# A change to a kernel

A Trainium2 kernel in raw Bass. Each change is traced through the code before it is run; then its result is given, and at the end why.

## The inputs

The reference program's inputs, by name, type and shape:

~~~text
dense_ctx: float32 [1024, 16]
ids: int32 [1024, 50]
tbl_0: float32 [1250, 300]
tbl_1: float32 [1250, 300]
tbl_2: float32 [1250, 300]
tbl_3: float32 [1000, 300]
tbl_4: float32 [1250, 300]
tbl_5: float32 [1250, 300]
tbl_6: float32 [1000, 300]
tbl_7: float32 [12500, 300]
tbl_8: float32 [1000, 300]
tbl_9: float32 [12500, 300]
tbl_10: float32 [1250, 300]
tbl_11: float32 [1000, 300]
tbl_12: float32 [1250, 300]
tbl_13: float32 [1000, 300]
tbl_14: float32 [1250, 300]
tbl_15: float32 [1250, 300]
tbl_16: float32 [1250, 300]
tbl_17: float32 [1000, 300]
tbl_18: float32 [12500, 300]
tbl_19: float32 [12500, 300]
tbl_20: float32 [1250, 300]
tbl_21: float32 [12500, 300]
tbl_22: float32 [1250, 300]
tbl_23: float32 [1250, 300]
tbl_24: float32 [1250, 300]
tbl_25: float32 [12500, 300]
tbl_26: float32 [1250, 300]
tbl_27: float32 [1000, 300]
tbl_28: float32 [1250, 300]
tbl_29: float32 [1250, 300]
tbl_30: float32 [1000, 300]
tbl_31: float32 [1250, 300]
tbl_32: float32 [1000, 300]
tbl_33: float32 [1000, 300]
tbl_34: float32 [1000, 300]
tbl_35: float32 [1000, 300]
tbl_36: float32 [1250, 300]
tbl_37: float32 [1250, 300]
tbl_38: float32 [1250, 300]
tbl_39: float32 [1000, 300]
tbl_40: float32 [1000, 300]
tbl_41: float32 [1000, 300]
tbl_42: float32 [1000, 300]
tbl_43: float32 [1000, 300]
tbl_44: float32 [1000, 300]
tbl_45: float32 [1000, 300]
tbl_46: float32 [1000, 300]
tbl_47: float32 [1000, 300]
tbl_48: float32 [1000, 300]
tbl_49: float32 [1000, 300]
r_label_embedding: float32 [1024, 200, 300]
W_top1: float32 [216, 512]
b_top1: float32 [512]
W_top2: float32 [512, 256]
b_top2: float32 [256]
W_top3: float32 [256, 1]
L0_rec_w1: float32 [300, 8]
L0_rec_b1: float32 [8]
L0_rec_w2: float32 [8, 1]
L0_rec_w3: float32 [300, 8]
L0_rec_b3: float32 [8]
L0_rec_w4: float32 [8, 1]
L0_rec_w5: float32 [600, 300]
L0_rec_b5: float32 [300]
L0_rec_w6: float32 [300, 300]
L0_rec_b6: float32 [300]
L0_rec_w7: float32 [44850, 300]
L0_rec_b7: float32 [300]
L0_rec_w8: float32 [600, 300]
L0_rec_b8: float32 [300]
L0_rec_v: float32 [300, 4]
~~~

## The kernel

This version passes the check below. Parts that the changes do not touch are left out, as marked.

~~~python
import concourse.bass as bass
import numpy as np
from concourse import mybir
BATCH, FEATS, EMB, KEYS = 1024, 50, 300, 200
DENSE, HID1, HID2, RANK, ATT = 16, 512, 256, 4, 8
VOCAB = [1250, 1250, 1250, 1000, 1250, 1250, 1000, 12500, 1000, 12500, 1250, 1000, 1250, 1000, 1250,
         1250, 1250, 1000, 12500, 12500, 1250, 12500, 1250, 1250, 1250, 12500, 1250, 1000, 1250, 1250,
         1000, 1250, 1000, 1000, 1000, 1000, 1250, 1250, 1250, 1000] + [1000] * 10
ROWS = sum(VOCAB)
PAD = float(np.float32(-2 ** 32 + 1))
LEAST = float(np.finfo(np.float32).min)
P = 128
BT = BATCH // P
CH = EMB // 3
HALF = P // 2
XT = FEATS // 2
XW = EMB + 1
PARTS, PSAM = 4, 16
ROUNDS = 6
BLOCK = [0, 5, 9, 13, 17, 21, 25]
NXB = len(BLOCK) - 1
GROUPS, BLK, SUB = 5, 30, 15
WIN = 2 * BLK
LEFT = 11
TILES_C = WIN + LEFT
KT = GROUPS * TILES_C
NPAIR = (KT + 1) // 2
H2W = EMB + 100
NEARBY = 8
ORDER = []
for n_ in range(WIN):
    ORDER.append(("window", n_))
    if n_ % 5 == 4 and n_ // 5 < LEFT:
        ORDER.append(("left", n_ // 5))
JOIN = [0, 125, 224, 316, 390, 511, 601, 685]
END = [j + KT for j in JOIN]
NSTEP = max(END)
FROM = 331
NF, NH = 6, 7
AHEAD = {1: 16, 2: 10, 3: 6, 4: 6}
AHEAD_IN = 5
LEFT_AHEAD = 5
LA = max(AHEAD.values())
NS = 4
WS, HS = 5, 3
GAP = 9
ZK = 5
ZT = KEYS // ZK
ZR = 5
Z_RATE = {4: 2.8, 3: 1.6, 2: 2.4, 1: 1.7, 0: 5.0}
TAIL, TOP = 5, 4
JOINS = [4] + [2] * (BT - 1)
LAST_IN = [j - 1 for j in JOINS]
H_UNITS = 3
FIRST_JOINS, WINS_IN = 2, 3
ATT_STEPS = 13
SWAPS = 3
STAGES, WEIGHED, POOL_FROM = 4, 4, 8
ROWS_FIRST = 22
BESIDE = {2: 32, 3: 37, 4: 31, 5: 30, 6: 22, 7: 18, 8: 20, 9: 24, 10: 19, 11: 17,
          12: 18, 13: 14, 14: 16, 15: 17, 16: 12, 17: 14}
BEGIN = {n_: sum(BESIDE[a] for a in range(2, n_)) for n_ in range(2, 19)}
ACC, ABANK, OUT8, POOLED, MISC = 0, 4, 6, 6, 7
FOLD = 0
def row_of(s, t, e):
    return 64 * t + 32 * s + e
def feature(c, s, t, e):
    return 150 * s + BLK * c + SUB * t + e
def split_index(n):
    s, r = divmod(n, BLK)
    return s, r // SUB, r % SUB
def left_pairs():
    out = [(BLK * s + a, BLK * s + b) for s in range(2) for a in range(BLK) for b in range(a + 1, BLK)]
    out += [(a, BLK + b) for a in range(NEARBY, BLK) for b in range(NEARBY, BLK)]
    return out
def pair_indices():
# ... lines 77 to 80 left out
    for c in range(GROUPS):
        for a, (kind, n) in enumerate(ORDER):
            k = TILES_C * c + a
            if kind == "window":
# ... lines 85 to 87 left out
                ok[k] = True
                if s == 1 and SUB * t + e < NEARBY:
                    ok[k, 4 * BLK:] = False
            else:
                for p, (x, y) in enumerate(pairs[P * n:P * (n + 1)]):
                    i[k, p], j[k, p], ok[k, p] = feature(c, *split_index(x)), feature(c, *split_index(y)), True
    return i, j, ok
def selectors():
    one = np.zeros((P, WIN), np.float32)
    for n in range(WIN):
        r = row_of(*split_index(n))
        one[[r, r + SUB], n] = 1
    both = np.zeros((P, LEFT, 2, P), np.float32)
    for n, (x, y) in enumerate(left_pairs()):
        for a, f in enumerate((x, y)):
            r = row_of(*split_index(f))
            both[[r, r + SUB], n // P, a, n % P] = 1
    return np.concatenate([one, both.reshape(P, -1), np.eye(P, dtype=np.float32)], axis=1)
def active(s):
    return sorted((t for t in range(BT) if JOIN[t] <= s < END[t]), key=lambda t: SLOT[t])
def slots():
    out = {}
    for t in range(BT):
        held = {out[a]: END[a] for a in range(t)}
        free = [b for b in range(NS) if held.get(b, -GAP) + GAP <= JOIN[t]]
        out[t] = min(free, key=lambda b: (held.get(b, -1), b))
    return out
SLOT = slots()
BEFORE = {t: max([a for a in range(t) if SLOT[a] == SLOT[t]], default=None) for t in range(BT)}
OUT_BANK = [OUT8 if t in BEFORE.values() else ACC + SLOT[t] for t in range(BT)]
def runs(s):
    out, n = [], 0
    at = [SLOT[t] for t in active(s)]
    while n < len(at):
        m = n + 1
        while m < len(at) and (m == n + 1 or at[m] - at[m - 1] == at[n + 1] - at[n]):
            m += 1
        step = at[n + 1] - at[n] if m - n > 1 else 1
        out.append((n, slice(at[n], at[m - 1] + 1, step), m - n))
        n = m
    return out
def tile_of(s):
    c, a = divmod(s % KT, TILES_C)
    return c, ORDER[a][0], ORDER[a][1]
def left_count(s):
    full, a = divmod(s, TILES_C)
    return full * LEFT + sum(kind == "left" for kind, _ in ORDER[:a])
def left_step(n):
    full, m = divmod(n, LEFT)
    return full * TILES_C + ORDER.index(("left", m))
FULL_AT, FULL_FREE = [], []
at_, holder_ = 0, [None] * (NF * NS)
for s_ in range(NSTEP):
# ... lines 141 to 146 left out
BUNCH, BUNCH_OF = [], []
for s_ in range(NSTEP):
# ... lines 149 to 152 left out
ISSUE, MADE_AT = [], {}
# ... lines 154 to 159 left out
PAIR_BEGIN = [s for s in range(NSTEP) if s % KT % 2 == 0]
PAIR_END = [min(b + 1, b // KT * KT + KT - 1) for b in PAIR_BEGIN]
SPLIT_PAIRS = [q for q, b in enumerate(PAIR_BEGIN)
               if b >= FROM and len(active(b)) == len(active(PAIR_END[q])) >= NS - 1]
SPLIT_STEP = [False] * NSTEP
for q_ in SPLIT_PAIRS:
    SPLIT_STEP[PAIR_BEGIN[q_]:PAIR_END[q_] + 1] = [True] * (PAIR_END[q_] + 1 - PAIR_BEGIN[q_])
SPLIT_SUM = [sum(SPLIT_STEP[:s_ + 1]) for s_ in range(NSTEP)]
def is_split(s):
    return SPLIT_STEP[s]
def split_steps(s):
    return SPLIT_SUM[s]
def pair_at(s):
    return PAIR_BEGIN.index(s if s in PAIR_BEGIN else s - 1)
def on_pool(r):
    return r % (3 if len(active(PAIR_BEGIN[SPLIT_PAIRS[r]])) == NS else 2) != 0
def low_counts(r):
    n = sum(on_pool(a) for a in range(r + 1))
    return n, r + 1 - n
def plan():
    taken, at = set(), {}
    lefts = {ISSUE[p] - LEFT_AHEAD for p in range(NSTEP) if tile_of(p)[1] == "left"}
    def place(key, s):
        while s in taken or s in lefts:
            s += 1
        taken.add(s)
        at[key] = s
        return s
# ... lines 188 to 203 left out
        assert s + WINS_IN <= ISSUE[JOIN[t]], (t, s, JOIN[t])
    for u in range(FIRST_JOINS, JOINS[0]):
        place(("join", 0, u), 3 * (u - FIRST_JOINS) + 2 - LA)
    for u in range(TAIL - H_UNITS):
        place(("tail", 0, H_UNITS + u), 3 * u)
    dots, fin = {}, {}
    s, t, done, credit = 0, 0, 0, 0.0
    zend = {}
    while t < BT:
        a = len(fin)
        if a < BT and s >= END[a] + 1 and (a == 0 or s > fin[a - 1]) and (
                a == 0 or OUT_BANK[a] != OUT8 or s > zend.get(a - 1, s)):
            fin[a] = place(("fin", a, 0), s) + 2
        if t in fin and s > fin[t]:
            credit = min(credit + Z_RATE[len(active(s + AHEAD[4]))], 8.0)
            n = min(int(credit), KEYS - done)
            credit -= n
            if n:
                dots[s] = (t, done, done + n)
            done += n
            if done == KEYS:
                zend[t] = s
                b = max(s, NSTEP + 3) + 1
                for u in range(TOP):
                    b = place(("top", t, u), b) + 1
                t, done = t + 1, 0
        s += 1
    loops = max([s, *at.values()]) + 1
    return at, split_at, fin, dots, zend, loops
UNIT_AT, HSPLIT_AT, FIN_AT, DOTS, ZEND, LOOPS = plan()
UNITS_OF = {}
for key_, s_ in UNIT_AT.items():
    UNITS_OF.setdefault(s_, []).append(key_)
LEFT_AT = {}
for p_ in range(NSTEP):
    if tile_of(p_)[1] == "left":
        in_ = max([UNIT_AT["join", t_, LAST_IN[t_]] + 1 for t_ in active(p_) if t_ > 0], default=-LA)
        LEFT_AT.setdefault(min(max(ISSUE[p_] - LEFT_AHEAD, in_, -LA), ISSUE[p_]), []).append(p_)
UNIT = {}
for key_ in [("tail", 0, u_) for u_ in range(H_UNITS)] + [("join", 0, u_) for u_ in range(FIRST_JOINS)]:
    UNIT[key_] = len(UNIT)
for s_ in range(-LA, LOOPS):
    for p_ in LEFT_AT.get(s_, ()):
        UNIT["left", p_, 0] = len(UNIT)
    for key_ in UNITS_OF.get(s_, ()):
        UNIT[key_] = len(UNIT)
def window_of(s):
    c, kind, m = tile_of(s)
    return c + GROUPS * split_index(m)[0] if kind == "window" else -1
FIRST_USE = {next(s for s in range(KT) if window_of(s) >= 4 * u_ - GROUPS): u_ for u_ in range(FIRST_JOINS, JOINS[0])}
assert all(UNIT_AT["join", 0, u_] < ISSUE[s_] for s_, u_ in FIRST_USE.items())
CHUNK_AT = {}
for s_, (t_, a_, b_) in DOTS.items():
    for k_ in range(a_, b_):
        if k_ % ZK == ZK - 1:
            CHUNK_AT[t_ * ZT + k_ // ZK] = s_
def beside(s):
    for n in range(2, 18):
        if BEGIN[n] <= s < BEGIN[n] + BESIDE[n]:
            return n, s - BEGIN[n], BESIDE[n]
    return None
def share(total, parts, n):
    return range(total * n // parts, total * (n + 1) // parts)
def block_of(t):
    return max(t - 1, 0) // PARTS
def build(nc, t_table, t_ids, t_offs, t_le, t_w7, t_vi, t_vj, t_att, t_w5, t_w6, t_w8,
          t_wt1, t_bt1, t_wt2, t_bt2, t_wt3, t_dense, t_ident, t_sel, t_mask, t_pick, out):
    f32, f32r, i32 = mybir.dt.float32, mybir.dt.float32r, mybir.dt.int32
    ALU, ACT, AX = mybir.AluOpType, mybir.ActivationFunctionType, mybir.AxisListType
    from contextlib import ExitStack
    ctx = ExitStack()
    with ctx:
        top = 16512
        def sb(name, shape, dt=f32, at=None):
            nonlocal top
            size = 4 * int(np.prod(shape[1:]))
            size = -(-size // 32) * 32
            if at is None:
                at = top
                top += size
            ends[name] = at + size
            return nc.alloc_sbuf_tensor_at(name, shape, dt, offset=at)
        ends = {}
        def sem(name):
            return ctx.enter_context(nc.semaphore(name))
# ... lines 289 to 296 left out
        out8 = sb("out8", [P, BT, EMB])
# ... lines 298 to 318 left out
        le = sb("le", [P, ZR, ZK, EMB], at=ends["w7L"])
# ... lines 320 to 329 left out
        zc = sb("zc", [P, BT, KEYS + DENSE], at=small)
# ... lines 331 to 359 left out
        ps = ctx.enter_context(nc.psum_tensor("ps", [P, 8, 512], f32))
# ... lines 361 to 369 left out
        le_in = [sem(f"le_in{g}") for g in range(ZR)]
# ... lines 371 to 389 left out
        rsum_done = sem("rsum_done")
        q_done = sem("q_done")
        hs_high = sem("hs_high")
        hs_low = sem("hs_low")
        spread_i = sem("spread_i")
        product = sem("product")
        high = sem("high")
        low = sem("low")
        high_w7 = sem("high_w7")
        low_w7_pool = sem("low_w7_pool")
        low_w7_dve = sem("low_w7_dve")
        summed = sem("summed")
        f7_out = sem("f7_out")
        out8_mm = sem("out8_mm")
        zdone = sem("zdone")
        unit_mm = sem("unit_mm")
        unit_ev = sem("unit_ev")
        def cols(n, m):
            return slice(n * P, (n + m) * P)
        def shared(p, n, m):
            at = (p - BUNCH[BUNCH_OF[p]][0]) * len(active(p)) + n
            return slice(at * P, (at + m) * P)
        def ring(p, n, m):
            return slice((FULL_AT[p] + n) * P, (FULL_AT[p] + n + m) * P)
        rows_out = nc.dram_tensor("rows_out", (BT, EMB + P, P), f32).ap()
        block = ctx.enter_context(nc.Block())
        @block.sync
        def _(sp):
            for dst, src in ((ids[:, :], t_ids), (offs[:, :], t_offs), (w2rep[:, :, :], t_att[:, :, 0:P]),
                             (w1row[:, :, :], t_att[:, :, P:P + XW]), (sel[:, :], t_sel), (mask[:, :, :], t_mask),
                             (ident[:, :], t_ident)):
                sp.dma_start(dst, src).then_inc(att_in, 16)
            sp.dma_start(stage[:, :], t_pick).then_inc(stage_in, 16)
            sp.wait_ge(x_in[0][0], 16 * BLOCK[1])
            sp.dma_start(vi, t_vi).then_inc(v_in, 16)
            sp.dma_start(vj, t_vj).then_inc(v_in, 16)
            sp.wait_ge(x_in[0][NXB - 1], 16 * PARTS)
            for dst, src, done in ((w6T, t_w6, fold_in), (w8, t_w8, fold_in), (w5, t_w5, const_in)):
                sp.dma_start(dst[0:CH, :, :], src[0:CH, :, :]).then_inc(done, 16)
                sp.dma_start(dst[CH:CH + 1, :, :], src[CH:CH + 1, :, :]).then_inc(done, 16)
            for dst, src in ((bt1[:, :], t_bt1), (bt2[:, :], t_bt2), (wt3[:, :], t_wt3)):
                sp.dma_start(dst, src).then_inc(const_in, 16)
            def load_w7(n):
                if n >= WS:
                    if n - WS in SPLIT_PAIRS:
                        r = SPLIT_PAIRS.index(n - WS)
                        if on_pool(r):
                            sp.wait_ge(low_w7_pool, low_counts(r)[0])
                        else:
                            sp.wait_ge(low_w7_dve, low_counts(r)[1])
                    else:
                        sp.wait_ge(summed, PAIR_END[n - WS] + 1)
                kp = PAIR_BEGIN[n] % KT // 2
                sp.dma_start(w7[:, n % WS, :, :].rearrange("p k u -> p (k u)"), t_w7[kp, :, :]
                             ).then_inc(w7_in[n % WS], 16)
            def load_le(c):
                if c >= ZR:
                    sp.wait_ge(zdone, c - ZR + 1)
                else:
                    sp.wait_ge(pooled, 2 * BT * NXB)
                t, a = divmod(c, ZT)
                sp.dma_start(le[:, c % ZR, :, :].rearrange("p k u -> p (k u)"),
                             t_le[t * P:(t + 1) * P, a * ZK * EMB:(a + 1) * ZK * EMB]).then_inc(le_in[c % ZR], 16)
            ahead = 2 * WS - 2
            first_le = max(FROM, UNIT_AT["tail", BT - 1, TAIL - 1]) + 20
            n, c = 0, 0
            for s in range(-LA - ahead, LOOPS):
                while n < len(PAIR_BEGIN) and PAIR_BEGIN[n] <= s + ahead:
                    load_w7(n)
                    n += 1
                if s == first_le:
                    sp.wait_ge(unit_ev, UNIT["tail", BT - 1, TAIL - 1] + 1)
                    sp.dma_start(wt1[:, :, :], t_wt1).then_inc(dense_in, 16)
                    sp.dma_start(wt2[:, :, :], t_wt2).then_inc(dense_in, 16)
                    sp.dma_start(zc[:, :, KEYS:], t_dense.rearrange("(t p) c -> p t c", p=P)).then_inc(dense_in, 16)
                while c < BT * ZT and s >= first_le and (c < ZR or CHUNK_AT[c - ZR] <= s):
                    load_le(c)
                    c += 1
                for t in range(BT):
                    if s == UNIT_AT["top", t, TOP - 1] + 1:
                        sp.wait_ge(unit_ev, UNIT["top", t, TOP - 1] + 1)
                        sp.dma_start(out[:, t * P:(t + 1) * P], yrow[:, t % 2, :]).then_inc(y_out[t % 2], 16)
            for t in range(BT):
                if UNIT_AT["top", t, TOP - 1] + 1 >= LOOPS:
                    sp.wait_ge(unit_ev, UNIT["top", t, TOP - 1] + 1)
                    sp.dma_start(out[:, t * P:(t + 1) * P], yrow[:, t % 2, :]).then_inc(y_out[t % 2], 16)
            for n in range(2):
                sp.wait_ge(y_out[n], BT // 2 * 16)
        @block.gpsimd
        def _(pool):
            nc.gpsimd.memset(padrow[:, :], PAD).then_inc(init_done, 1)
            nc.gpsimd.memset(x[:, :, :, EMB:XW], 1.0).then_inc(init_done, 1)
            nc.gpsimd.memset(hs[:, :, :].bitcast(f32), 0.0).then_inc(init_done, 1)
            nc.gpsimd.memset(lone_at[:, :, :], LEAST).then_inc(init_done, 1)
            nc.gpsimd.memset(neg_at[:, :, :], LEAST).then_inc(init_done, 1)
            pool.wait_ge(att_in, 7 * 16)
            for n in range(2 * BT):
                slot = n % 2
                if n >= 2:
                    pool.wait_ge(pooled, (n - 2) * NXB + 1)
                nc.gpsimd.tensor_tensor(idx[:, slot, :], ids[:, n * XT:(n + 1) * XT], offs[:, :],
                                        ALU.add).then_inc(idx_ready, 1)
                pool.wait_ge(idx_ready, n + 1)
                for b in range(NXB):
                    if n >= 2 and b:
                        pool.wait_ge(pooled, (n - 2) * NXB + b + 1)
                    for t in range(BLOCK[b], BLOCK[b + 1]):
                        nc.gpsimd.indirect_dma_start(
                            out=x[:, slot, t, 0:EMB], out_offset=None, in_=t_table,
                            in_offset=bass.IndirectOffsetOnAxis(ap=idx[:, slot, t:t + 1], axis=0),
                        ).then_inc(x_in[slot][b], 16)
            def low_part(p):
                n = len(active(p)) * P
                pool.wait_ge(high, split_steps(p))
                if split_steps(p) > NH:
                    pool.wait_ge(summed, p - NH + 1)
                nc.gpsimd.tensor_tensor(crossL[:, p % NH, 0:n], full[:, ring(p, 0, len(active(p)))],
                                        crossH[:, p % NH, 0:n].bitcast(f32), ALU.subtract).then_inc(low, 1)
            def low_weights(r):
                m = SPLIT_PAIRS[r]
                pool.wait_ge(high_w7, r + 1)
                nc.gpsimd.tensor_tensor(w7L[:, r % HS, :, :], w7[:, m % WS, :, :],
                                        w7H[:, r % HS, :, :].bitcast(f32), ALU.subtract).then_inc(low_w7_pool, 1)
            for s in range(-LA, NSTEP):
                for r, m in enumerate(SPLIT_PAIRS):
                    if PAIR_BEGIN[m] - 3 == s and on_pool(r):
                        low_weights(r)
                for p in MADE_AT.get(s, ()):
                    if is_split(p):
                        low_part(p)
        @block.vector
        def _(dve):
            def scores(n, ts):
                slot = n % 2
                for t in ts:
                    if t == 0 and n > 0:
                        dve.wait_ge(es_done, n)
                    if t in BLOCK:
                        m = BLOCK.index(t)
                        dve.wait_ge(x_in[slot][m], (n // 2 + 1) * 16 * (BLOCK[m + 1] - BLOCK[m]))
                    if n > 0 or t > 1:
                        dve.wait_ge(score_step, n * XT + (t - 1))
                    for head in range(2):
                        last = nc.vector.scalar_tensor_tensor(
                            junkv[:, 2 * ((t + slot) % 2) + head, :], x[:, slot, t, 0:EMB], 1.0,
                            wv[:, head, 0:EMB], ALU.mult, ALU.mult, accum_out=score[:, head, t:t + 1])
                    last.then_inc(score_step, 1)
            def maxima(n, stage):
                done = n * ATT_STEPS
                rest = es[:, :, 1:XT].rearrange("p h (f j) -> p h j f", j=PARTS)
                if stage == 0:
                    dve.wait_ge(abs_done, (n + 1) * XT)
                    nc.vector.tensor_scalar(iszero[:, :], absum[:, :], 0.0, None, ALU.is_equal).then_inc(att_step, 1)
                    dve.wait_ge(att_step, done + 1)
                    dve.wait_ge(es_done, n + 1)
                    nc.vector.nop(nofuse=True)
                    for head in range(2):
                        last = nc.vector.copy_predicated(es[:, head, :], iszero[:, :], padrow[:, :])
                    last.then_inc(att_step, 1)
                    dve.wait_ge(att_step, done + 2)
                    nc.vector.reduce_max(mx[:, :, :], rest, AX.X).then_inc(att_step, 1)
                elif stage == 1:
                    dve.wait_ge(swap_step, n * SWAPS + 1)
                    nc.vector.tensor_tensor(lone[:, :], lone[:, :], es[:, :, 0], ALU.max).then_inc(att_step, 1)
                    dve.wait_ge(att_step, done + 4)
                    lv = lone[:, :]
                    lv = bass.AP(lv.tensor, lv.offset, [lv.ap[0], [1, 2], [0, PARTS]])
                    nc.vector.copy_predicated(lone_at[:, :, :], mask[:, :, :], lv).then_inc(att_step, 1)
                    dve.wait_ge(att_step, done + 5)
                    nc.vector.tensor_tensor(mx[:, :, :], mx[:, :, :], lone_at[:, :, :], ALU.max).then_inc(att_step, 1)
                elif stage == 2:
                    dve.wait_ge(swap_step, n * SWAPS + 2)
                    nc.vector.tensor_tensor(mx[:, :, :], mx[:, :, :], mxo[:, :, :], ALU.max).then_inc(att_step, 1)
                else:
                    dve.wait_ge(swap_step, n * SWAPS + 3)
                    nc.vector.tensor_tensor(mx[:, :, :], mx[:, :, :], mxo[:, :, :], ALU.max).then_inc(att_step, 1)
                    dve.wait_ge(att_step, done + 8)
                    nc.vector.stream_shuffle(mxo[:, :, :], mx[:, :, :], [a ^ PSAM for a in range(32)]
                                             ).then_inc(att_step, 1)
                    dve.wait_ge(att_step, done + 9)
                    nc.vector.tensor_tensor(mx[:, :, :], mx[:, :, :], mxo[:, :, :], ALU.max).then_inc(att_step, 1)
                    dve.wait_ge(att_step, done + 10)
                    nc.vector.tensor_scalar(negmax[:, :, :], mx[:, :, :], -1.0, None, ALU.mult).then_inc(att_step, 1)
                    dve.wait_ge(att_step, done + 11)
                    nc.vector.copy_predicated(neg_at[:, :, :], mask[:, :, :], negmax[:, :, :]).then_inc(att_step, 1)
                    dve.wait_ge(att_step, done + 12)
                    nc.vector.reduce_max(neg_lone[:, :], neg_at[:, :, :], AX.X).then_inc(att_step, 1)
            def reciprocal(n):
                dve.wait_ge(pooled, (n + 1) * NXB)
                nc.vector.reciprocal(rsum[:, n % 2:n % 2 + 1], ps[:, POOLED, EMB:XW]).then_inc(rsum_done, 1)
            def spread(n):
                dve.wait_ge(ew_done, n + 1)
                if n > 0:
                    dve.wait_ge(pooled, n * NXB)
                e = ew[:, :, 0:1]
                v = sel[:, 0:HALF]
                nc.vector.tensor_tensor(
                    pm[:, 0:P].rearrange("p (j h b) -> p j h b", j=PARTS, h=2),
                    bass.AP(e.tensor, e.offset, [e.ap[0], [0, PARTS], [XT, 2], [0, PSAM]]),
                    bass.AP(v.tensor, v.offset, [v.ap[0], [PSAM, PARTS], [0, 2], [1, PSAM]]),
                    ALU.mult).then_inc(lone_done, 1)
            def spread_rest(n):
                e = ew[:, :, 1:2]
                v = sel[:, HALF:HALF + PSAM]
                nc.vector.tensor_tensor(
                    pm[:, P:].rearrange("p (t h b) -> p t h b", h=2, b=PSAM),
                    bass.AP(e.tensor, e.offset, [e.ap[0], [1, XT - 1], [XT, 2], [0, PSAM]]),
                    bass.AP(v.tensor, v.offset, [v.ap[0], [0, XT - 1], [0, 2], [1, PSAM]]),
                    ALU.mult).then_inc(pm_done, 1)
            def low_half(t):
                dve.wait_ge(hs_high, t + 1)
                hv = h2[:, t, 0:EMB].rearrange("p (s a e) -> p a s e", s=2, e=SUB)
                sv = hs[:, :, :].rearrange("p c (t s e) -> p (c t) s e", t=2, s=2)
                nc.vector.tensor_tensor(sv[:, :, :, SUB:2 * SUB], hv, sv[:, :, :, 0:SUB].bitcast(f32),
                                        ALU.subtract).then_inc(hs_low, 1)
            def products(p):
# ... lines 606 to 619 left out
                if kind == "left":
                    dve.wait_ge(unit_ev, UNIT["left", p, 0] + 1)
                    n = len(active(p))
                    last = nc.vector.scalar_tensor_tensor(
                        full[:, ring(p, 0, n)], ps[:, ABANK + BUNCH_OF[p] % 2, shared(p, 0, n)],
                        gate[:, p % KT:p % KT + 1], bsel[:, left_count(p) % 2, cols(0, n)], ALU.mult, ALU.mult)
                else:
                    g = c + GROUPS * split_index(m)[0]
                    for n, at, w in runs(p):
                        last = nc.vector.scalar_tensor_tensor(
                            full[:, ring(p, n, w)].rearrange("p (t b) -> p t b", b=P),
                            ps[:, ABANK + BUNCH_OF[p] % 2, shared(p, n, w)].rearrange("p (t b) -> p t b", b=P),
                            gate[:, p % KT:p % KT + 1], wins[:, at, g, :], ALU.mult, ALU.mult)
                last.then_inc(product, 1)
            def low_weights(r):
                m = SPLIT_PAIRS[r]
                dve.wait_ge(high_w7, r + 1)
                nc.vector.tensor_tensor(w7L[:, r % HS, :, :], w7[:, m % WS, :, :],
                                        w7H[:, r % HS, :, :].bitcast(f32), ALU.subtract).then_inc(low_w7_dve, 1)
            def key_scores(t, a, b):
                for k in range(a, b):
                    c = t * ZT + k // ZK
                    if k == 0:
                        dve.wait_ge(out8_mm, t + 1)
                        if t == 0:
                            dve.wait_ge(unit_ev, UNIT["tail", BT - 1, TAIL - 1] + 1)
                    if k % ZK == 0:
                        dve.wait_ge(le_in[c % ZR], (c // ZR + 1) * 16)
                    last = nc.vector.scalar_tensor_tensor(
                        le[:, c % ZR, k % ZK, :], le[:, c % ZR, k % ZK, :], 1.0, ps[:, OUT_BANK[t], 0:EMB],
                        ALU.mult, ALU.mult, accum_out=zc[:, t, k:k + 1])
                    if k % ZK == ZK - 1:
                        last.then_inc(zdone, 1)
            nc.vector.memset(qT[96:CH + 1, 0, :, :], 1.0).then_inc(init_done, 1)
            dve.wait_ge(wv_ready, 1)
            dve.wait_ge(init_done, 6)
            scores(0, range(ROWS_FIRST))
            dve.wait_ge(v_in, 32)
            nc.vector.tensor_tensor(vi, vi, vj, ALU.mult).then_inc(g_step, 1)
            dve.wait_ge(g_step, 1)
            nc.vector.reduce_sum(gate[:, :], vi.rearrange("p (t c) -> p t c", c=RANK), AX.X).then_inc(g_step, 1)
# ... lines 661 to 697 left out
        def _(act):
            def absolutes(n, ts):
                slot = n % 2
                for t in ts:
                    if t in BLOCK:
                        m = BLOCK.index(t)
                        act.wait_ge(x_in[slot][m], (n // 2 + 1) * 16 * (BLOCK[m + 1] - BLOCK[m]))
                    if t == 0 and n > 0:
                        act.wait_ge(att_step, (n - 1) * ATT_STEPS + 1)
                    if n > 0 or t > 0:
                        act.wait_ge(abs_done, n * XT + t)
                    nc.scalar.activation(junka[:, :], x[:, slot, t, 0:EMB], ACT.Abs,
                                         accum_out=absum[:, t:t + 1]).then_inc(abs_done, 1)
            def exp_scores(n):
                act.wait_ge(score_step, (n + 1) * XT)
                if n > 0:
                    act.wait_ge(ew_done, n)
                for head in range(2):
                    last = nc.scalar.activation(es[:, head, :], score[:, head, :], ACT.Exp,
                                                bias=wv[:, head, EMB:XW])
                last.then_inc(es_done, 1)
            def swap(n, stage):
                done = n * ATT_STEPS
                if stage == 0:
                    act.wait_ge(att_step, done + 2)
                    nc.scalar.activation(lone[0:HALF, :], es[HALF:P, :, 0], ACT.Copy)
                    last = nc.scalar.activation(lone[HALF:P, :], es[0:HALF, :, 0], ACT.Copy)
                elif stage == 1:
                    act.wait_ge(att_step, done + 6)
                    nc.scalar.activation(mxo[0:HALF, :, :], mx[HALF:P, :, :], ACT.Copy)
                    last = nc.scalar.activation(mxo[HALF:P, :, :], mx[0:HALF, :, :], ACT.Copy)
                else:
                    act.wait_ge(att_step, done + 7)
                    for a in range(4):
                        b = a ^ 1
# ... lines 733 to 735 left out
            def exp_weights(n):
                act.wait_ge(att_step, (n + 1) * ATT_STEPS)
                if n > 0:
                    act.wait_ge(lone_done, n)
                    act.wait_ge(pm_done, n)
                for head in range(2):
                    for j in range(PARTS):
                        nc.scalar.activation(ew[:, head, 1 + j:XT:PARTS], es[:, head, 1 + j:XT:PARTS], ACT.Exp,
                                             bias=negmax[:, head, j:j + 1])
                    last = nc.scalar.activation(ew[:, head, 0:1], es[:, head, 0:1], ACT.Exp,
                                                bias=neg_lone[:, head:head + 1])
                last.then_inc(ew_done, 1)
            def spread(n, samples):
                if samples[0] == 0:
                    act.wait_ge(ew_done, n + 1)
                    if n > 0:
                        act.wait_ge(pooled, n * NXB)
                for b in samples:
                    last = nc.scalar.activation(
                        pm[:, P:].rearrange("p (t h b) -> p t h b", h=2, b=PSAM)[:, :, :, b],
                        ew[:, :, 1:XT].rearrange("p h t -> p t h"), ACT.Copy, scale=sel[:, HALF + b:HALF + b + 1])
                if samples[-1] == PSAM - 1:
                    last.then_inc(pm_done, 1)
            def normalise(n):
                act.wait_ge(rsum_done, n + 1)
                nc.scalar.activation(q[:, n % 2, :], ps[:, POOLED, 0:EMB],
                                     ACT.Copy, scale=rsum[:, n % 2:n % 2 + 1]).then_inc(q_done, 1)
            def tail_unit(t, j):
                blocks = ps[0:CH, MISC, 0:3 * P].rearrange("p (c b) -> p c b", c=3)
# ... lines 765 to 791 left out
            def high_half(t):
                act.wait_ge(unit_ev, UNIT["tail", t, H_UNITS - 1] + 1)
                if t > 0:
                    act.wait_ge(unit_ev, UNIT["join", t - 1, LAST_IN[t - 1]] + 1)
                act.wait_ge(init_done, 6)
                hv = h2[:, t, 0:EMB].rearrange("p (s a e) -> p a s e", s=2, e=SUB)
                sv = hs[:, :, :].rearrange("p c (t s e) -> p (c t) s e", t=2, s=2)
                nc.scalar.activation(sv[:, :, :, 0:SUB], hv, ACT.Copy).then_inc(hs_high, 1)
            def join_unit(t, j):
                act.wait_ge(unit_mm, UNIT["join", t, j] + 1)
# ... lines 802 to 822 left out
            def fin_unit(t):
                act.wait_ge(unit_mm, UNIT["fin", t, 0] + 1)
                if t > 0:
                    act.wait_ge(out8_mm, t)
                nc.scalar.activation(featT, ps[0:CH, MISC, 0:3 * P].rearrange("p (c b) -> p c b", c=3),
                                     ACT.Copy).then_inc(unit_ev, 1)
            def top_unit(t, j):
                act.wait_ge(unit_mm, UNIT["top", t, j] + 1)
                if j == 0:
                    last = nc.scalar.activation(zT[:, :, :], ps[0:108, MISC, 0:2 * P]
                                                .rearrange("p (c b) -> p c b", c=2), ACT.Copy)
                elif j == TOP - 1:
                    if t >= 2:
                        act.wait_ge(y_out[t % 2], t // 2 * 16)
                    last = nc.scalar.activation(yrow[0:1, t % 2, :], ps[0:1, MISC, 0:P], ACT.Copy)
                else:
                    dst, b_, n = ((y1, bt1, HID1 // P), (y2, bt2, HID2 // P))[j - 1]
                    for c in range(n):
                        last = nc.scalar.activation(dst[:, c, :], ps[:, MISC, c * P:(c + 1) * P], ACT.Relu,
                                                    bias=b_[:, c:c + 1])
                last.then_inc(unit_ev, 1)
            def unit(kind, t, j):
                if kind == "tail":
                    tail_unit(t, j)
                elif kind == "join":
                    join_unit(t, j)
                elif kind == "fin":
                    fin_unit(t)
                else:
                    top_unit(t, j)
            def left_rows(p):
                act.wait_ge(unit_mm, UNIT["left", p, 0] + 1)
                m = left_count(p)
                if m >= 2:
                    act.wait_ge(product, left_step(m - 2) + 1)
                n = len(active(p)) * P
                nc.scalar.activation(bsel[:, m % 2, 0:n], ps[:, MISC, 0:n], ACT.Copy).then_inc(unit_ev, 1)
            def high_part(p):
                n = len(active(p)) * P
                act.wait_ge(product, p + 1)
                if split_steps(p) > NH:
                    act.wait_ge(summed, p - NH + 1)
                elif split_steps(p) == 1:
                    act.wait_ge(pooled, 2 * BT * NXB)
                nc.scalar.activation(crossH[:, p % NH, 0:n], full[:, ring(p, 0, len(active(p)))], ACT.Copy).then_inc(high, 1)
            def high_weights(r):
                m = SPLIT_PAIRS[r]
                act.wait_ge(w7_in[m % WS], (m // WS + 1) * 16)
                if r >= HS:
                    act.wait_ge(summed, PAIR_END[SPLIT_PAIRS[r - HS]] + 1)
                elif r == 0:
                    act.wait_ge(pooled, 2 * BT * NXB)
                nc.scalar.activation(w7H[:, r % HS, :, :], w7[:, m % WS, :, :], ACT.Copy).then_inc(high_w7, 1)
            def f7_rows(t):
                act.wait_ge(summed, END[t])
                nc.scalar.activation(h2[:, t, 0:EMB], ps[:, ACC + SLOT[t], 0:EMB], ACT.Copy).then_inc(f7_out, 1)
            act.wait_ge(stage_in, 16)
            nc.scalar.activation(pick[:, :], stage[:, :], ACT.Copy).then_inc(picked, 1)
            act.wait_ge(wv_mm, 1)
            nc.scalar.activation(wv[:, :, :], ps[:, 0:2, 0:XW], ACT.Copy).then_inc(wv_ready, 1)
            act.wait_ge(wv_ready, 1)
            absolutes(0, range(XT))
            exp_scores(0)
            for piece in range(SWAPS):
                swap(0, piece)
            exp_weights(0)
            absolutes(1, range(ROWS_FIRST))
            normalise(0)
            act.wait_ge(fold_mm, 1)
            nc.scalar.activation(w68[:, 0, :], ps[0:CH + 1, FOLD, 0:EMB], ACT.Copy)
            nc.scalar.activation(w68[0:CH, 1:3, :], ps[0:CH, FOLD + 1:FOLD + 3, 0:EMB], ACT.Copy).then_inc(folded, 1)
            absolutes(1, range(ROWS_FIRST, XT))
            exp_scores(1)
# ... lines 896 to 907 left out
            for s in range(-LA, LOOPS):
# ... lines 909 to 916 left out
                if beside(s):
                    n, i, size = beside(s)
                    if 2 <= n - 1 < 2 * BT:
# ... lines 920 to 923 left out
                        if WEIGHED <= i < POOL_FROM:
                            spread(n - 1, share(PSAM, POOL_FROM - WEIGHED, i - WEIGHED))
                    if 2 <= n - 2 < 2 * BT and i == 0:
                        normalise(n - 2)
                    if n < 2 * BT:
                        absolutes(n, share(XT, size, i))
                        if i == size - 1:
                            exp_scores(n)
                for t in range(1, BT):
                    if HSPLIT_AT[t] == s:
                        high_half(t)
                for key in UNITS_OF.get(s, ()):
                    unit(*key)
                for t in range(BT):
                    if END[t] == s:
                        f7_rows(t)
        @block.tensor
        def _(pe):
            pe.wait_ge(att_in, 7 * 16)
            for head in range(2):
                last = nc.tensor.matmul(ps[:, head, 0:XW], w2rep[:, head, :], w1row[:, head, :],
                                        start=True, stop=True)
            last.then_inc(wv_mm, 1)
            def pool_rows(n, rounds):
                parts = pm[:, P:].rearrange("p (t m) -> p t m", m=2 * PSAM)
                for f in rounds:
                    if f == 0:
                        pe.wait_ge(pm_done, n + 1)
                        pe.wait_ge(lone_done, n + 1)
                        if n > 0:
                            pe.wait_ge(q_done, n)
                        nc.tensor.matmul(ps[:, POOLED, 0:XW], pm[:, 0:P], x[:, n % 2, 0, :], start=True, stop=False)
                    for j in range(PARTS):
                        t = PARTS * f + j
                        last = nc.tensor.matmul(ps[32 * j:32 * (j + 1), POOLED, 0:XW], parts[:, t, :],
                                                x[:, n % 2, 1 + t, :], start=False, stop=(f == ROUNDS - 1),
                                                tile_position=(0, 32 * j))
                    last.then_inc(pooled, 1)
            def fold_weights():
                pe.wait_ge(fold_in, 4 * 16)
                for a in range(3):
                    rows = slice(0, CH + 1) if a == 0 else slice(a * CH + 1, (a + 1) * CH + 1)
# ... lines 966 to 974 left out
            def ready(u):
                if u > 0:
                    pe.wait_ge(unit_ev, u)
            def transposes(src):
                for c in range(3):
                    last = nc.tensor.transpose(ps[0:CH, MISC, c * P:(c + 1) * P],
                                               src[:, c * CH:(c + 1) * CH], ident[:, :])
                return last
            def small_products(terms):
                for a, (lhs, rhs) in enumerate(terms):
                    last = nc.tensor.matmul(ps[:, MISC, 0:EMB], lhs, rhs, start=(a == 0), stop=(a == len(terms) - 1))
                return last
            def tail_unit(t, j):
                ready(UNIT["tail", t, j])
                rows = [CH + 1, CH, CH]
                if j == 0:
                    pe.wait_ge(q_done, t * 2 + 2)
                if j < 2:
                    last = transposes(q[:, j, :])
# ... lines 994 to 1002 left out
            def join_unit(t, j):
                ready(UNIT["join", t, j])
                if j == 0:
                    pe.wait_ge(hs_low, t + 1)
                for n in range(4):
                    b = 4 * j + n
                    if b < GROUPS:
                        last = nc.tensor.matmul(ps[:, MISC, n * P:(n + 1) * P], hs[:, b, :], unity, start=True, stop=True)
                    elif t == 0 and b < 3 * GROUPS:
                        w = (BLK * (b - GROUPS) + BLK) % EMB
                        last = nc.tensor.transpose(ps[:, MISC, n * P:(n + 1) * P], h2[:, t, w:w + P], ident[:, :])
                last.then_inc(unit_mm, 1)
            def fin_unit(t):
                ready(UNIT["fin", t, 0])
                pe.wait_ge(f7_out, t + 1)
                transposes(h2[:, t, 0:EMB]).then_inc(unit_mm, 1)
            def finish_out8(t):
                pe.wait_ge(unit_ev, UNIT["fin", t, 0] + 1)
                if t == 0:
                    pe.wait_ge(q_done, 2 * BT)
                if t > 0 and OUT_BANK[t] == OUT8:
                    pe.wait_ge(zdone, t * ZT)
                nc.tensor.matmul(ps[:, OUT_BANK[t], 0:EMB], ident[:, :], out8[:, t, :], start=True, stop=False)
                for c in range(3):
                    last = nc.tensor.matmul(ps[:, OUT_BANK[t], 0:EMB], featT[:, c, :], w8[0:CH, 3 + c, :], start=False,
                                            stop=(c == 2))
                last.then_inc(out8_mm, 1)
            def top_unit(t, j):
                ready(UNIT["top", t, j])
                if j == 0:
                    pe.wait_ge(zdone, (t + 1) * ZT)
                    pe.wait_ge(dense_in, 48)
                    for c in range(2):
                        last = nc.tensor.transpose(ps[0:108, MISC, c * P:(c + 1) * P],
                                                   zc[:, t, c * 108:(c + 1) * 108], ident[:, :])
                elif j == TOP - 1:
                    for k in range(HID2 // P):
                        last = nc.tensor.matmul(ps[0:1, MISC, 0:P], wt3[:, k:k + 1], y2[:, k, :],
                                                start=(k == 0), stop=(k == HID2 // P - 1))
                else:
                    src, w, kn, mn = ((zT, wt1, 2, HID1 // P), (y1, wt2, HID1 // P, HID2 // P))[j - 1]
                    for m in range(mn):
                        for k in range(kn):
                            last = nc.tensor.matmul(ps[:, MISC, m * P:(m + 1) * P], w[:, k, m * P:(m + 1) * P],
                                                    src[:, k, :], start=(k == 0), stop=(k == kn - 1))
                last.then_inc(unit_mm, 1)
            def unit(kind, t, j):
                if kind == "tail":
                    tail_unit(t, j)
                elif kind == "join":
                    join_unit(t, j)
                elif kind == "fin":
                    fin_unit(t)
                else:
                    top_unit(t, j)
            def left_features(p):
                c, kind, m = tile_of(p)
                ready(UNIT["left", p, 0])
                lhs = pick[:, WIN + (2 * m + 1) * P:WIN + (2 * m + 2) * P]
                for n, at, w in runs(p):
                    last = nc.tensor.matmul(ps[:, MISC, cols(n, w)].rearrange("p (t b) -> p t b", b=P),
                                            lhs, hT2[:, at, c, :], start=True, stop=True)
                last.then_inc(unit_mm, 1)
            def features(p):
                c, kind, m = tile_of(p)
                for t in range(BT):
                    if JOIN[t] == p:
                        pe.wait_ge(unit_ev, UNIT["join", t, 1] + 1)
                if kind == "left":
                    lhs = pick[:, WIN + 2 * m * P:WIN + (2 * m + 1) * P]
# ... lines 1073 to 1075 left out
                if BUNCH_OF[p] >= 2:
                    pe.wait_ge(product, BUNCH[BUNCH_OF[p] - 2][-1] + 1)
                for n, at, w in runs(p):
                    last = nc.tensor.matmul(ps[:, ABANK + BUNCH_OF[p] % 2, shared(p, n, w)]
                                            .rearrange("p (t b) -> p t b", b=P), lhs, hT2[:, at, c, :], start=True, stop=True)
                last.then_inc(spread_i, 1)
            def add(s):
                tiles = active(s)
                for t in tiles:
                    if JOIN[t] == s and BEFORE[t] is not None:
                        pe.wait_ge(f7_out, BEFORE[t] + 1)
                m, k = pair_at(s), s % KT % 2
                if is_split(s):
                    r = SPLIT_PAIRS.index(m)
                    if s == PAIR_BEGIN[m]:
                        if on_pool(r):
                            pe.wait_ge(low_w7_pool, low_counts(r)[0])
                        else:
                            pe.wait_ge(low_w7_dve, low_counts(r)[1])
                    pe.wait_ge(high, split_steps(s))
                    wh, wl = w7H[:, r % HS, k, :], w7L[:, r % HS, k, :]
                    for n, t in enumerate(tiles):
                        for w in (wh, wl):
                            nc.tensor.matmul(ps[:, ACC + SLOT[t], 0:EMB], crossH[:, s % NH, cols(n, 1)], w,
                                             start=(s == JOIN[t] and w is wh), stop=False)
                    pe.wait_ge(low, split_steps(s))
                    for n, t in enumerate(tiles):
                        last = nc.tensor.matmul(ps[:, ACC + SLOT[t], 0:EMB], crossL[:, s % NH, cols(n, 1)], wh,
                                                start=False, stop=(s == END[t] - 1))
                else:
                    if s == PAIR_BEGIN[m]:
                        pe.wait_ge(w7_in[m % WS], (m // WS + 1) * 16)
                    pe.wait_ge(product, s + 1)
                    for n, t in enumerate(tiles):
                        last = nc.tensor.matmul(ps[:, ACC + SLOT[t], 0:EMB], full[:, ring(s, n, 1)],
                                                w7[:, m % WS, k, :], start=(s == JOIN[t]), stop=(s == END[t] - 1))
                last.then_inc(summed, 1)
            pe.wait_ge(wv_ready, 1)
            pe.wait_ge(init_done, 6)
            pool_rows(0, range(ROUNDS))
            fold_weights()
            pool_rows(1, range(ROUNDS))
            pe.wait_ge(const_in, 5 * 16)
            pe.wait_ge(folded, 1)
            for j in range(H_UNITS):
                tail_unit(0, j)
            pe.wait_ge(picked, 1)
            for j in range(FIRST_JOINS):
                join_unit(0, j)
# ... lines 1125 to 1139 left out
def kernel(**inputs):
# ... lines 1141 to 1145 left out
    row = lo * EMB - lo * (lo + 1) // 2 + (hi - lo - 1)
# ... lines 1147 to 1150 left out
    v = a["L0_rec_v"]
    def rows(index):
        r = v[index]
        r[~ok] = 0
        return r[:KT].transpose(1, 0, 2).reshape(P, KT * RANK)
# ... lines 1156 to 1168 left out
    def chunks(w, b):
        m = a["L0_rec_" + w].reshape(-1, CH, EMB).transpose(1, 0, 2)
        more = np.zeros((1,) + m.shape[1:], np.float32)
        more[0, 0] = a["L0_rec_" + b]
        return np.concatenate([m, more], axis=0)
# ... lines 1174 to 1178 left out
    arrays = {
# ... lines 1180 to 1193 left out
        "sel": np.concatenate([np.tile(np.eye(HALF, dtype=np.float32), (2, 1)),
                               np.tile(np.eye(PSAM, dtype=np.float32), (8, 1))], axis=1),
# ... lines 1196 to 1200 left out
    for name, arr in arrays.items():
        arr = np.ascontiguousarray(arr)
        named[f"in_{name}"] = arr
        args.append(nc.dram_tensor(f"in_{name}", arr.shape, mybir.dt.from_np(arr.dtype), kind="ExternalInput").ap())
    args.append(nc.dram_tensor("out_y", (1, BATCH), mybir.dt.float32, kind="ExternalOutput").ap())
# ... lines 1206 to 1209 left out
~~~

## The check

Each version is built for the chip and then run in the instruction-level simulator with its race detector on. The run must end, and the outputs must be finite and agree with the reference within bounds. A version can fail by a data race, a semaphore race, a deadlock, NaN or inf, wrong values, a read of memory that it has not written, or a refusal by the build. The simulator fills memory that was never written with NaN and refuses most reads of bytes that still belong to an earlier tile.

## Change 1, to the kernel above

~~~diff
--- before.py
+++ after.py
@@ -48,6 +48,7 @@
 ZT = KEYS // ZK
 ZR = 5
 Z_RATE = {4: 2.8, 3: 1.6, 2: 2.4, 1: 1.7, 0: 5.0}
+Z_SHARED = [t * ZT + a for t in range(BT - 3, BT) for a in range(ZT) if a % 4 == 1]
 TAIL, TOP = 5, 4
 JOINS = [4] + [2] * (BT - 1)
 LAST_IN = [j - 1 for j in JOINS]
@@ -103,6 +104,11 @@
             r = row_of(*split_index(f))
             both[[r, r + SUB], n // P, a, n % P] = 1
     return np.concatenate([one, both.reshape(P, -1), np.eye(P, dtype=np.float32)], axis=1)
+def scored(t):
+    return [k for k in range(KEYS) if t * ZT + k // ZK not in Z_SHARED]
+def chunk_counts(c):
+    n = sum(a <= c for a in Z_SHARED)
+    return c + 1 - n, n
 def active(s):
     return sorted((t for t in range(BT) if JOIN[t] <= s < END[t]), key=lambda t: SLOT[t])
 def slots():
@@ -216,12 +222,12 @@
             fin[a] = place(("fin", a, 0), s) + 2
         if t in fin and s > fin[t]:
             credit = min(credit + Z_RATE[len(active(s + AHEAD[4]))], 8.0)
-            n = min(int(credit), KEYS - done)
+            n = min(int(credit), len(scored(t)) - done)
             credit -= n
             if n:
-                dots[s] = (t, done, done + n)
+                dots[s] = (t, scored(t)[done:done + n])
             done += n
-            if done == KEYS:
+            if done == len(scored(t)):
                 zend[t] = s
                 b = max(s, NSTEP + 3) + 1
                 for u in range(TOP):
@@ -253,10 +259,12 @@
 FIRST_USE = {next(s for s in range(KT) if window_of(s) >= 4 * u_ - GROUPS): u_ for u_ in range(FIRST_JOINS, JOINS[0])}
 assert all(UNIT_AT["join", 0, u_] < ISSUE[s_] for s_, u_ in FIRST_USE.items())
 CHUNK_AT = {}
-for s_, (t_, a_, b_) in DOTS.items():
-    for k_ in range(a_, b_):
+for s_, (t_, keys_) in DOTS.items():
+    for k_ in keys_:
         if k_ % ZK == ZK - 1:
             CHUNK_AT[t_ * ZT + k_ // ZK] = s_
+for c_ in Z_SHARED:
+    CHUNK_AT[c_] = CHUNK_AT[c_ + 2]
 def beside(s):
     for n in range(2, 18):
         if BEGIN[n] <= s < BEGIN[n] + BESIDE[n]:
@@ -402,6 +410,9 @@
         f7_out = sem("f7_out")
         out8_mm = sem("out8_mm")
         zdone = sem("zdone")
+        row_out = sem("row_out")
+        zmul = sem("zmul")
+        zsum = sem("zsum")
         unit_mm = sem("unit_mm")
         unit_ev = sem("unit_ev")
         def cols(n, m):
@@ -444,7 +455,10 @@
                              ).then_inc(w7_in[n % WS], 16)
             def load_le(c):
                 if c >= ZR:
-                    sp.wait_ge(zdone, c - ZR + 1)
+                    if c - ZR in Z_SHARED:
+                        sp.wait_ge(zsum, chunk_counts(c - ZR)[1])
+                    else:
+                        sp.wait_ge(zdone, chunk_counts(c - ZR)[0])
                 else:
                     sp.wait_ge(pooled, 2 * BT * NXB)
                 t, a = divmod(c, ZT)
@@ -517,6 +531,14 @@
                 for p in MADE_AT.get(s, ()):
                     if is_split(p):
                         low_part(p)
+            for a, c in enumerate(Z_SHARED):
+                t = c // ZT
+                pool.wait_ge(le_in[c % ZR], (c // ZR + 1) * 16)
+                pool.wait_ge(row_out, t - Z_SHARED[0] // ZT + 1)
+                row = out8[:, t, :]
+                nc.gpsimd.tensor_tensor(le[:, c % ZR, :, :], le[:, c % ZR, :, :],
+                                        bass.AP(row.tensor, row.offset, [row.ap[0], [0, ZK], [1, EMB]]),
+                                        ALU.mult).then_inc(zmul, 1)
         @block.vector
         def _(dve):
             def scores(n, ts):
@@ -636,8 +658,8 @@
                 dve.wait_ge(high_w7, r + 1)
                 nc.vector.tensor_tensor(w7L[:, r % HS, :, :], w7[:, m % WS, :, :],
                                         w7H[:, r % HS, :, :].bitcast(f32), ALU.subtract).then_inc(low_w7_dve, 1)
-            def key_scores(t, a, b):
-                for k in range(a, b):
+            def key_scores(t, keys):
+                for k in keys:
                     c = t * ZT + k // ZK
                     if k == 0:
                         dve.wait_ge(out8_mm, t + 1)
@@ -876,6 +898,16 @@
             def f7_rows(t):
                 act.wait_ge(summed, END[t])
                 nc.scalar.activation(h2[:, t, 0:EMB], ps[:, ACC + SLOT[t], 0:EMB], ACT.Copy).then_inc(f7_out, 1)
+            def score_row(t):
+                act.wait_ge(out8_mm, t + 1)
+                nc.scalar.activation(out8[:, t, :], ps[:, OUT_BANK[t], 0:EMB], ACT.Copy).then_inc(row_out, 1)
+            def sum_keys(c):
+                act.wait_ge(zmul, Z_SHARED.index(c) + 1)
+                t, a = divmod(c, ZT)
+                for k in range(ZK):
+                    last = nc.scalar.activation(le[:, c % ZR, k, :], le[:, c % ZR, k, :], ACT.Copy,
+                                                accum_out=zc[:, t, a * ZK + k:a * ZK + k + 1])
+                last.then_inc(zsum, 1)
             act.wait_ge(stage_in, 16)
             nc.scalar.activation(pick[:, :], stage[:, :], ACT.Copy).then_inc(picked, 1)
             act.wait_ge(wv_mm, 1)
@@ -937,6 +969,11 @@
                 for t in range(BT):
                     if END[t] == s:
                         f7_rows(t)
+                    if FIN_AT[t] == s and any(c // ZT == t for c in Z_SHARED):
+                        score_row(t)
+                for c in Z_SHARED:
+                    if CHUNK_AT[c] == s:
+                        sum_keys(c)
         @block.tensor
         def _(pe):
             pe.wait_ge(att_in, 7 * 16)
@@ -1021,7 +1058,7 @@
                 if t == 0:
                     pe.wait_ge(q_done, 2 * BT)
                 if t > 0 and OUT_BANK[t] == OUT8:
-                    pe.wait_ge(zdone, t * ZT)
+                    pe.wait_ge(zdone, chunk_counts(t * ZT - 1)[0])
                 nc.tensor.matmul(ps[:, OUT_BANK[t], 0:EMB], ident[:, :], out8[:, t, :], start=True, stop=False)
                 for c in range(3):
                     last = nc.tensor.matmul(ps[:, OUT_BANK[t], 0:EMB], featT[:, c, :], w8[0:CH, 3 + c, :], start=False,
@@ -1030,7 +1067,9 @@
             def top_unit(t, j):
                 ready(UNIT["top", t, j])
                 if j == 0:
-                    pe.wait_ge(zdone, (t + 1) * ZT)
+                    pe.wait_ge(zdone, chunk_counts((t + 1) * ZT - 1)[0])
+                    if any(c // ZT == t for c in Z_SHARED):
+                        pe.wait_ge(zsum, chunk_counts((t + 1) * ZT - 1)[1])
                     pe.wait_ge(dense_in, 48)
                     for c in range(2):
                         last = nc.tensor.transpose(ps[0:108, MISC, c * P:(c + 1) * P],
~~~

### Trace

1. Diff by hunk.
- `Z_SHARED`: chunks with `a % 4 == 1` for t = 5, 6, 7.
- `scored`, `chunk_counts`: key lists and counts.
- `plan`: `dots` holds key lists, and a tile ends at `len(scored(t))`.
- `CHUNK_AT`: built from lists, with shared chunks taking the step of c+2.
- Semaphores `row_out`, `zmul`, `zsum`.
- `load_le`: a slot is freed by `zsum` or by a recounted `zdone`.
- Pool: multiplies `le` by `out8[:, t, :]` after its loop.
- DVE: `key_scores(t, keys)`.
- ACT: `score_row` (reads `OUT_BANK[t]`, writes `out8`) and `sum_keys` (reads and writes `le`, accumulates into `zc`), plus their calls.
- PE: `finish_out8` and `top_unit` waits.

2. Numbers. ZT = 40, so the shared chunks are 201, 205, ..., 237, then 241..277, then 281..317: thirty in all, ten per tile. `scored(t)` has 150 keys for t = 5..7 and 200 otherwise. `chunk_counts(201)` = (201, 1), `chunk_counts(239)` = (230, 10), `chunk_counts(319)` = (290, 30). DVE increments `zdone` once per unshared chunk, 290 in all. The counts agree.

3. Does DVE keep its first-key waits? Chunk 0 of each tile is unshared, so k == 0 is in every list, and each listed chunk has all five keys. `le_in` is therefore waited at `k % ZK == 0` and `zdone` is raised at the end. The call site is in lines left out. The tuple is now (t, keys) and the function takes two arguments, but whether the call unpacks it cannot be seen.

4. Ring reuse. `load_le(206)` uses slot 1, whose last user was 201, and waits `zsum >= 1`. `load_le(207)` follows 202 and waits `zdone >= chunk_counts(202)[0]` = 202, which counts 0..200 and 202. `load_le(319)` follows 314 (a = 34, unshared) and waits for its own count. Each old user is named by the wait. `zsum` sits on the last of five ACT operations, ACT is strict FIFO, and that chain starts from `zmul`, so Pool is also finished with the slot.

5. Can another load satisfy Pool's `le_in` wait? For c = 201, slot 1 needs 41·16. The next increment on that semaphore belongs to 206, which is held behind `zsum >= 1`, hence behind Pool's own multiply. No foreign increment can meet it.

6. Pool operands: `le` is [P, 5, 300] float32 in SBUF. The second input is a row with step 0 over five and step 1 over 300, with partitions from dim 0. No PSUM is touched, and output and input coincide element for element. The row is written by `score_row` before `row_out` reaches t − 5 + 1, and Pool waits for exactly that.

7. Does `score_row` overwrite `out8[:, t, :]` too early? Its printed reader is the first matmul of `finish_out8(t)`. `out8_mm` is raised on the last matmul of that group, and PE matmuls complete in program order. `act.wait_ge(out8_mm, t + 1)` closes this.

8. Pool's multiplies come after all of `range(-LA, NSTEP)`. Does ACT wait on them while Pool still needs ACT? KT = 355, so END = 355, 480, 579, 671, 745, 866, 956, 1040. Splits need at least three active tiles, which holds only until 866. Dots run from about 360: tile 0 ends near 442, tile 1 near 565, tile 2 near 660, tile 3 near 755, tile 4 near 874. Tile 5 starts near 875, and `CHUNK_AT[201]` is the end of chunk 203, about 881. Pool's last `low_part` concerns a step below 866 and needs only ACT work before that. Pool has then left its loop, although ACT has not. No cycle.

9. Later trips. Pool's 241 needs `row_out >= 2`, from ACT near step 959. Until then ACT needs only `zmul <= 10`, all for tile 5. Tile 6 runs about 960 to 1039 and tile 7 about 1044 to 1075. `top` units start at 1044 and each follows its tile's `zend`. `CHUNK_AT[c + 2]` exists at the edge too: a = 37 takes a = 39, which is unshared. `sum_keys` therefore precedes the `top` unit that waits for `zsum`.

10. A ring cycle? DVE needs chunk c+5 only after passing c+2, and `sum_keys(c)` sits at the step of c+2. ACT there needs `zmul`, which needs `load_le(c)`, which needs c−5. Everything points to earlier chunks. SP issues `load_w7` eight steps ahead, before `load_le` in the same step. ACT's wait in `score_row` needs PE's `finish_out8`, whose call is in lines left out. DVE's dots begin after `fin[t]`, which suggests the same step.

11. `zc`: ACT accumulates into a*5..a*5+4, DVE into other columns, the DMA into 200 upward. PE's transpose waits `zdone` 230/260/290, `zsum` 10/20/30 and `dense_in`. Every column is written before it is read.

12. PSUM banks. Slots: tiles 4..7 take 0..3, so `OUT_BANK` is 1, 2, 3 for t = 5..7. Nothing printed writes those banks after `finish_out8`. Both ACT and DVE read them once `out8_mm` reaches t+1. For tile 5, DVE is about six steps behind, but for tiles 6 and 7 its first dot follows `FIN_AT` by one step, and nothing orders the two reads. The PSUM page says that two engines reading one bank and quadrant together collide on silicon, reads against reads included. The bytes are not changed by either side, so it is not a conflict of data. Whether the check's detector counts two reads is not settled by the code, and this stays open.

13. Values: Pool multiplies in fp32 and ACT sums in fp32 through its accumulator, a use `absolutes` already makes. The product and the order of summation match the old dot within rounding. No new allocation is made.

14. Weighing. Counts, ring, Pool order and `zc` hold. The riskiest new access is ACT's read of `ps[:, OUT_BANK[t], 0:EMB]` beside DVE's. `wait_ge(out8_mm, t + 1)` orders it after the writer but not against the other reader. As two reads leave the data intact, a pass is the likelier forecast, with a bank conflict as the leading alternative.

Verdict before the run: it passes the check (chance of passing: 66 in 100).

### Result

The version failed with a data race.

~~~text
PsumBankConflict: PSUM bank conflict (core 0): DVE READ(ps) and the earlier Activation READ(ps) both use PSUM bank 1, partitions 0-31, and nothing orders them: the earlier instruction is Activation instruction #2026 and engine DVE is only synchronized with Activation instructions through #2025.
Prior Instruction I-16990 : ACT Activation wait:S[out8_mm]>=6 out=[dt.float32@out8_56_set+1500:[[2400, 128], [1, 300]]] in=[dt.float32@ps_set+512:[[4096, 128], [1, 300]], 0, 1, 0] func=ActivationFunctionType.Copy  update:S[row_out]++1
Current Instruction I-11259 : DVE TensorScalarPtr wait:S[le_in0]>=656 out=[dt.float32@le_74_set:[[7500, 128], [1, 300]], dt.float32@zc_80_set+1080:[[1728, 128], [1, 1]]] in=[dt.float32@le_74_set:[[7500, 128], [1, 300]], 1, dt.float32@ps_set+512:[[4096, 128], [1, 300]]] op0=AluOpType.mult reverse0=False op1=AluOpType.mult reverse1=False apply_transpose=False is_tensor_scalar_addr=False is_scalar_tensor_tensor=True is_tensor_tensor_scan=False negate_second_output=False 
~~~

## Trying a fix

Step 12 found this. Bank 1 is `OUT_BANK[5]`: Activation #2026 is `score_row(5)` (`out8`+1500 = 5·300), and the DVE read is chunk 200 (`le_in0` >= 656 = 41·16). Six steps order nothing. DVE's first key must wait for `row_out`, for tiles 5 to 7.

~~~diff
--- before.py
+++ after.py
@@ -664,4 +664,6 @@
                     if k == 0:
                         dve.wait_ge(out8_mm, t + 1)
+                        if any(a // ZT == t for a in Z_SHARED):
+                            dve.wait_ge(row_out, t - Z_SHARED[0] // ZT + 1)
                         if t == 0:
                             dve.wait_ge(unit_ev, UNIT["tail", BT - 1, TAIL - 1] + 1)
~~~

`row_out` is raised by the copy itself, so counts 1, 2 and 3 put each tile's first DVE read after ACT's; later keys follow in DVE order. `score_row(t)` sits at `FIN_AT[t]`, before the first dot, and needs no key of its own tile, so a cycle is unlikely, though the loop orders are partly left out. No space is added. The remaining risk is a fault hidden in the Pool or `sum_keys` path. Chance of passing: 86 in 100.

The patched version passed the check.

The pass confirms that `row_out` orders ACT's read before DVE's first key in tiles 5 to 7, and that the new wait closes no cycle in this build. The patched version was not run on a chip. The patch cures the fault. DVE, from the first key of each of these tiles on, now waits for ACT's copy; the sharing with Pool and ACT stays. The try leaned on loop orders partly left out, and said so.

## Why change 1 failed

The deciding rule is the Trainium skill's, in its page on PSUM: two engines may not use one bank and quadrant at once, two reads included. On trn2 it measured a `PSUM_COLLISION` error and wrong read data, so results on a chip are at risk if the reads overlap. Before the change DVE was the only reader of the finished row, so the wait on `out8_mm` sufficed.

The trace in hindsight. Step 12 found the pair and then left it open: "The bytes are not changed by either side, so it is not a conflict of data." Step 14 turned that into a pass: "As two reads leave the data intact". The PSUM page cited in step 12 says the opposite of intact: colliding readers mostly get wrong data. The check's printed list names a data race without saying whether two reads of a bank count, so step 12 was right that the detector was not settled there; the page's measured rule should still have weighed against a pass.

Step 12 also set tile 5 apart because DVE is "about six steps behind". A step number in the plan is only a place in each engine's program, and tile 5 is the tile that failed. Comparing the two printed waits, both `wait_ge(out8_mm, t + 1)`, and seeing that only Pool waited on `row_out`, was enough to show beforehand that neither of these two waits orders one read after the other. The DVE loop that calls `key_scores` is left out, so only the message settles that nothing else did.

The chunk counts, ring reuse and slot numbers of steps 2, 4 and 12 recount correctly.

To carry over. When a change adds a second engine's read of a PSUM bank, look for a semaphore, or a chain of waits, between the two readers as well as from the writer to each. Reads of one bank and quadrant by two engines conflict when nothing orders them, and distance in a step plan orders nothing.
